# A change to a kernel

A Trainium2 kernel in raw Bass. Each change is traced through the code before it is run; then its result is given, and at the end why.

## The inputs

From the reference program:

~~~python
kernel_name = 'mk_xattn_ffn_d1_seqx_r4_8e1ab7'
~~~

The reference program's inputs, by name, type and shape:

~~~text
x: float32 [64, 256, 256]
ctx_1024: float32 [64, 120, 256]
L0_xattn_Wq: float32 [256, 256]
L0_xattn_bq: float32 [256]
L0_xattn_Wk: float32 [256, 256]
L0_xattn_bk: float32 [256]
L0_xattn_Wv: float32 [256, 256]
L0_xattn_bv: float32 [256]
L0_xattn_ln_gamma: float32 [256]
L0_xattn_ln_beta: float32 [256]
L0_ffn_gate_w: float32 [16, 256]
L0_ffn_expert_w: float32 [16, 256, 256]
L0_ffn_expert_b: float32 [16, 256]
~~~

## The kernel

This version passes the check below. Parts that the changes do not touch are left out, as marked.

~~~python
from contextlib import ExitStack
import concourse.bass as bass
from concourse import mybir
F32 = mybir.dt.float32
F32R = mybir.dt.float32r
BF16 = mybir.dt.bfloat16
I32 = mybir.dt.int32
U32 = mybir.dt.uint32
ALU = mybir.AluOpType
ACT = mybir.ActivationFunctionType
AX_X = mybir.AxisListType.X
P = 128
NB, S, D = 64, 256, 256
SC = 120
NH = 16
E = 16
NT = S // P
KC = D // P
# ... lines 19 to 21 left out
W0_COL, W1_COL, S_COL, ID_COL, POS_COL, RANK_COL, E0_COL, E1_COL = range(D, D + 8)
# ... lines 23 to 29 left out
ROWS = SPARE + BINS * P
# ... lines 31 to 40 left out
MIXED = PAIRS - BINS
# ... lines 42 to 48 left out
FIRST_FOLD, FOLD_STEPS = SUM_STEP + 2, 3
FIRST_HEAD = FIRST_FOLD + FOLD_STEPS
BIAS_STEPS = [FIRST_FOLD + FOLD_STEPS * g for g in range(GROUPS)]
# ... lines 52 to 57 stand in the diff
        self.c = c
    def __sub__(self, n):
        return Batch(self.c - n)
    def __add__(self, n):
        return Batch(self.c + n)
    def exists(self):
        return 0 <= self.c < NB
    def times(self, k, plus=0):
        return k * self.c + plus
    def uses(self, bufs, k):
        return k * (self.c // bufs + 1)
    def buf(self, bufs):
        return self.c % bufs
# ... lines 71 to 96 left out
def table_reader(nc, eng, table, column, max_val):
    regs = [eng.alloc_register(f"column{column}_{n}") for n in range(V)]
    def read(k, i):
        count = min(P - i * V, V) if isinstance(i, int) else V
        row = column * 2 + k
# ... lines 102 to 108 stand in the diff
    with ExitStack() as ctx:
        def sb(name, shape, dt=F32):
            return ctx.enter_context(nc.sbuf_tensor(name, shape, dt))
        def ps(name, shape, dt=F32):
            return ctx.enter_context(nc.psum_tensor(name, shape, dt))
        def sem(name):
            return ctx.enter_context(nc.semaphore(name))
        ident = sb("ident", [P, P])
# ... lines 117 to 119 left out
        before = sb("before", [P, P], BF16)
# ... lines 121 to 125 left out
        bin_base = sb("bin_base", [P, NT, 2, E])
        base_less = sb("base_less", [P, 2, E])
# ... lines 128 to 135 stand in the diff
        idle = sb("idle", [P, 2 * D], BF16)
        kv_bias = sb("kv_bias", [SC, 2 * D])
# ... lines 138 to 140 left out
        bq_sb = sb("bq_sb", [P, KC])
# ... lines 142 to 147 left out
        x_beta, x1 = [y[:, 8 * NT + 2 * NT * n:8 * NT + 2 * NT * (n + 1)].rearrange("p (b t) d -> p b t d", t=NT)
                      for n in range(2)]
# ... lines 150 to 160 stand in the diff
        st = sb("st", [P, 3, 2, NT, 3])
        lnv = sb("lnv", [P, 3, NT])
        rstd = sb("rstd", [P, 3, 2, NT])
        sigma = sb("sigma", [P, NT])
# ... lines 165 to 190 left out
        cut = sb("cut", [P, 2, BINS])
# ... lines 192 to 208 left out
        put_at = sb("put_at", [P, V], I32)
        row_head = sb("row_head", [P, RB, 2, KC, P], F32R)
# ... lines 211 to 217 stand in the diff
        ps_mg = ps("ps_mg", [P, 512])
        ps_att = ps("ps_att", [P, NT, D])
# ... lines 220 to 226 stand in the diff
        YB = len(ps_y)
        first_rt, first_y = [ps_rt[0], ps_rt[2]], [ps_y[0], ps_y[2]]
        ps_fold = ps_ht[:].rearrange("p c t n -> p (c t n)")
        s_wkv = [sem(f"kv_weights{c}_loaded") for c in range(KC)]
        s_wq = sem("query_weights_loaded")
# ... lines 232 to 235 left out
        s_ident = sem("identity_made")
        s_mask = sem("head_mask_made")
# ... lines 238 to 249 left out
        s_const = sem("pool_constants_made")
# ... lines 251 to 263 left out
        s_row = [sem(f"rows_scattered{n}") for n in range(4)]
        s_mv = [sem(f"moments{n}_ready") for n in range(3)]
# ... lines 266 to 288 stand in the diff
        s_topi = sem("top_indices_ready")
        s_gap = sem("gap_ready")
# ... lines 291 to 341 left out
        block = ctx.enter_context(nc.Block(no_gpsimd_drain=True))
        @block.sync
        def _(sp):
            def load(b):
                n = b.buf(4)
                if b.c >= 4:
                    sp.wait_ge(s_xb, (b - 4).times(1, 1))
                    sp.wait_ge(s_h, (b - 4).times(1, 1))
                    sp.wait_ge(s_crest, (b - 4).times(1, 1))
                sp.dma_start(x_sb[:, n], batch_of(x_v, b)).then_inc(s_x[n], 16)
                sp.dma_start(c_sb[:, n], batch_of(ctx_t, b)).then_inc(s_c[n], 16)
            load(Batch(0))
# ... lines 354 to 360 stand in the diff
            sp.dma_start(beta_sb[:], beta.partition_broadcast(P)).then_inc(s_beta, 16)
            sp.dma_start(gamma_sb[:], gamma.partition_broadcast(P)).then_inc(s_gamma, 16)
            sp.dma_start(wg[:], gate_t.rearrange("(c p) n -> p c n", p=P)).then_inc(s_wg, 16)
            sp.dma_start(be_in[:], be.rearrange("(p n) -> p n", p=P)).then_inc(s_be_in, 16)
            load(Batch(2))
            load(Batch(3))
            sp.dma_start(slab_sum.rearrange("p m j -> p (m j)"), we_slabs[0]).then_inc(s_slab0, 16)
            def prepare_experts(step):
# ... lines 369 to 371 left out
                for n in pieces(step - 4, 1):
                    sp.dma_start(we[:, :, piece(n)],
                                 we_t.rearrange("(c p) n -> p c n", p=P)[:, :, piece(n)]
                                 ).then_inc(s_we[n // (WE_PIECES // 2)], 16)
                if step in (LEAD - 4, LEAD - 3):
                    q = step - (LEAD - 4)
                    spare = bins[0][SPARE + 4 * q * P:SPARE + 4 * (q + 1) * P, :].rearrange("(j p) d -> p j d", p=P)
                    sp.dma_start(spare[:, :, 0:D], zeros[:, 0:D].unsqueeze(1).to_broadcast([P, 4, D])
                                 ).then_inc(s_init, 16)
                    sp.dma_start(spare[:, :, D:ROW], pad_facts[:, 1, 4 * q:4 * q + 4, :]).then_inc(s_init, 16)
                if step == 0:
                    sp.wait_ge(s_const, 2)
                    ends = bins[0][REGION:REGION + MIDDLES, :].rearrange("(r n) d -> n r d", n=REGION)[0:P]
                    sp.dma_start(ends[:, :, 0:D], zeros[:, 0:D].unsqueeze(1).to_broadcast([P, BINS, D])
                                 ).then_inc(s_init, 16)
                    sp.dma_start(ends[:, :, D:ROW], pad_facts[:, 0, BINS:2 * BINS, :]).then_inc(s_init, 16)
            def fill_second(n):
                rows1 = bins[1][n * FILL * P:(n + 1) * FILL * P, :].rearrange("(n p) d -> p n d", p=P)
                sp.dma_start(rows1[:, :, 0:2 * D], zeros[:].unsqueeze(1).to_broadcast([P, FILL, 2 * D])
# ... lines 391 to 393 left out
            def step(s):
                nxt = s + 4
# ... lines 396 to 402 left out
            for n in range(4):
                sp.wait_ge(s_row[n], 32 * (NB // 4))
# ... lines 405 to 441 left out
        @block.gpsimd
        def _(pool):
            steps = [0]
            def done(ins):
                steps[0] += 1
                ins.then_inc(s_step, 1)
                pool.wait_ge(s_step, steps[0])
            done(pool.memset(ident[:], 0.0))
            pool.affine_select(out=ident[:], in_=ident[:], compare_op=ALU.not_equal, fill=1.0, base=0,
                               pattern=[[-1, P]], channel_multiplier=1).then_inc(s_ident, 1)
# ... lines 452 to 458 left out
            def context_rest(b):
                pool.wait_ge(s_chead, b.times(1, 1))
                if b.c >= 2:
                    pool.wait_ge(s_pkv, (b - 2).times(1, 1))
                pool.tensor_tensor(c_rest[:, b.buf(2)], c_sb[:, b.buf(4)],
# ... lines 464 to 469 stand in the diff
            done(pool.affine_select(out=mask, in_=mask, compare_op=ALU.is_ge, fill=0.0, base=0,
                                    pattern=[[0, KC], [-G, P // G], [0, G]], channel_multiplier=1))
            pool.affine_select(out=mask, in_=mask, compare_op=ALU.is_ge, fill=0.0, base=G - 1,
                               pattern=[[0, KC], [G, P // G], [0, G]], channel_multiplier=-1).then_inc(s_mask, 1)
# ... lines 474 to 491 left out
            for o, sign in enumerate((1, -1)):
                done(pool.iota(steps_of[:, :, o], [[sign * REGION, BINS]], base=sign * REGION, channel_multiplier=0,
# ... lines 494 to 499 stand in the diff
            pool.iota(ids, [[S, 4], [1, NT]], base=0, channel_multiplier=NT).then_inc(s_const, 1)
            pool.wait_ge(s_beta, 16)
            def make_pads():
                pool.wait_ge(s_const, 1)
# ... lines 504 to 509 left out
                pool.iota(tile_facts.bitcast(I32)[:, :, ID_COL - D], [[P, TILES]], base=PAD_ID,
                          channel_multiplier=1).then_inc(s_const, 1)
            def add_slab(n):
# ... lines 513 to 516 left out
                pool.dma_start(slab_sum.rearrange("p m j -> p (m j)"), we_slabs[n], accum_op=ALU.add
                               ).then_inc(s_slab, 16)
            def add_bias(g):
# ... lines 520 to 524 left out
                pool.dma_start(we[:, :, group(g)],
                               be_dram[group(g)].partition_broadcast(P).unsqueeze(1).to_broadcast([P, KC, GROUP * D]),
# ... lines 527 to 530 left out
            def step(s):
                p = s - 1
                if p.exists():
                    pool.wait_ge(s_x1, p.times(NT, NT))
                if (s + 1).exists():
                    context_rest(s + 1)
                if s.exists():
                    n = s.buf(2)
                    pool.wait_ge(s_x[s.buf(4)], s.uses(4, 16))
# ... lines 540 to 545 left out
                if f.exists():
                    r = rows[:, f.buf(4)]
                    if f.c >= 4:
                        pool.wait_ge(s_row[f.buf(4)], (f - 4).uses(4, 32))
# ... lines 550 to 553 left out
                    if f.c < NB - 1:
                        pool.wait_ge(s_w0, f.times(1, 1))
                        pool.tensor_tensor(r[:, :, W1_COL], r[:, :, W0_COL], exps[:, :, E + 1], ALU.mult).then_inc(s_w1, 1)
# ... lines 557 to 563 left out
                    for t in range(NT):
                        pool.indirect_dma_start(
# ... lines 566 to 568 left out
                            in_offset=None).then_inc(s_row[f.buf(4)], 16)
# ... lines 570 to 594 left out
        @block.tensor
        def _(pe):
# ... lines 597 to 599 left out
            def start_ranks():
                pe.wait_ge(s_const, 1)
# ... lines 602 to 604 left out
            for _ in range(WARM_START):
                pe.matmul(ps_q[0][:], idle[:, 0:P], idle[:], start=True, stop=True)
            pe.wait_ge(s_ident, 1)
            def project_kv(s):
                pe.wait_ge(s_crest, s.times(1, 1))
                if s.c >= 1:
                    pe.wait_ge(s_kv, (s - 1).times(1, 1))
                for c in range(KC):
                    if s.c == 0:
                        pe.wait_ge(s_wkvr, c + 1)
                    head, rest = c_head[:, s.buf(2), c, :], c_rest[:, s.buf(2), c, :]
                    pe.matmul(ps_kv[0:SC, :], head, wkv_head[:, c, :], start=(c == 0), stop=False)
# ... lines 617 to 631 stand in the diff
                if b.c >= 1:
                    pe.wait_ge(s_ht, (b - 1).times(1, 1))
                if b.c >= 2:
                    pe.wait_ge(s_gfold, 1)
                for c in range(KC):
                    for t in range(NT):
                        mm = pe.transpose(ps_ht[:, c, t, :], h[:, b.buf(4), t, c * P:(c + 1) * P], ident[:])
# ... lines 639 to 661 stand in the diff
                    pe.wait_ge(s_h2t, (b - 1).times(1, 1))
                for c in range(KC):
# ... lines 664 to 681 stand in the diff
            def close_ranks(b):
                pe.wait_ge(s_pick, b.times(1, 1))
# ... lines 684 to 686 left out
            def rank_tokens(b):
                pe.wait_ge(s_oh, b.times(1, 1))
                if b.c >= 1:
                    close_ranks(b - 1)
                counted(0, before, b, 0)
                counted(1, ones_bf, b, 0)
                counted(1, before, b, 1).then_inc(s_prk, 1)
            def sum_gate_columns(b):
                pe.wait_ge(s_wg, 16)
                pe.wait_ge(s_ht, b.times(1, 1))
                for c in range(KC):
                    mm = pe.matmul(ps_fold[:, 0:E], minus_ones[:], wg[:, c, :], start=(c == 0), stop=(c == KC - 1))
                mm.then_inc(s_gsum, 1)
# ... lines 700 to 726 stand in the diff
            pe.wait_ge(s_found, 1)
            pe.transpose(ps_kv[0:4, 0:P], found[:].rearrange("p q c -> p (q c)"), ident[:]).then_inc(s_tt, 1)
            pe.wait_ge(s_new, 1)
            pe.matmul(ps_rank[:, 0:P], new_rows, ident[:], start=True, stop=True).then_inc(s_spread, 1)
            keep_warm(ps_q[0], WARM_LOADS)
            def transpose_tile(j, t, bank):
                for c in range(KC):
                    at = D + c * P
                    mm = pe.transpose(bank[:, t, c, :],
                                      row_in[:, 2 * (j % PAIRS) + t, at:at + P], ident[:])
                return mm
            def transpose_rows(k, i, j):
                pe.wait_ge(s_in[j % PAIRS], rows_loaded(k, i, j))
                mm = transpose_tile(j, 0, ps_rt[j % RB])
                if not mixed_pair(i, j):
                    mm = transpose_tile(j, 1, ps_rt[j % RB])
                mm.then_inc(s_prt, 1)
# ... lines 744 to 746 left out
            def offsets(k, i):
                at = places(k, i)
                if isinstance(i, int) and i == TRIPS - 1:
                    pe.load(expert_regs, expert_at[:])
                    at = at + [nc.snap(r, min_val=0, max_val=(E - 1) * D) for r in expert_regs]
                return at
            def products_with(j, t, columns, o):
                for c in range(KC):
# ... lines 755 to 758 left out
                    mm = pe.matmul(o, heads, we_rest[:, c, columns], start=False, stop=(c == KC - 1))
# ... lines 760 to 762 left out
            def products(k, i, j, at):
                pe.wait_ge(s_rt, pair_number(k, i, j) + 1)
                bank = ps_y[j % YB]
                if mixed_pair(i, j):
                    for o in range(2):
                        mm = products_with(j, 0, bass.ds(at[2 * j + o], D), bank[:, o, :])
                else:
                    products_tile(j, 0, at, bank)
                    mm = products_tile(j, 1, at, bank)
                mm.then_inc(s_py, 1)
            def first_pair(k, at, bank):
# ... lines 774 to 779 left out
                products_tile(0, 0, at, first_y[0]).then_inc(s_py0, 1)
                transpose_rows(k, 0, 1)
                pe.wait_ge(s_rt, pair_number(k, 0, 0) + 1)
                products_tile(0, 1, at, first_y[1]).then_inc(s_py, 1)
            def multiply(k, i):
                at = first_at if first_trip(i) else offsets(k, i)
                for j in range(PAIRS):
# ... lines 787 to 790 left out
                    if not (first_trip(i) and j == 0):
                        products(k, i, j, at)
# ... lines 793 to 797 left out
            for k in range(2):
# ... lines 799 to 802 left out
                first_pair(k, first_at, (ps_q[0], ps_rank)[k])
                expert_bodies(pe, multiply, k, peel_first=1, peel_last=1)
        @block.scalar
        def _(act):
# ... lines 807 to 809 left out
            def context_head(b):
                act.wait_ge(s_c[b.buf(4)], b.uses(4, 16))
                if b.c >= 2:
                    act.wait_ge(s_pkv, (b - 2).times(1, 1))
                act.activation(c_head[:, b.buf(2)], c_sb[:, b.buf(4)], ACT.Copy).then_inc(s_chead, 1)
            context_head(Batch(0))
            def inverse_root(n, b):
                act.wait_ge(s_mv[n], b.times(1, 1))
                act.activation(lnv[:, n, :], st[:, n, b.buf(2), :, 2], ACT.Ln, bias=eps[:, 0:1],
# ... lines 819 to 847 stand in the diff
                    r = rows[:, b.buf(4), t, :]
                    a = act.activation(r[:, 0:D], x1[:, b.buf(2), t, :], ACT.Identity, bias=r[:, S_COL:S_COL + 1])
                a.then_inc(s_h2, 1)
# ... lines 851 to 857 stand in the diff
                                       bias=nmr[:, t:t + 1], scale=rstd[:, 0, b.buf(2), t:t + 1])
# ... lines 859 to 896 stand in the diff
                if 0 <= g < GROUPS:
                    e = g * GROUP + n % GROUP
                    if n < GROUP:
                        act.wait_ge(s_fold[g % 2], 16 * (g // 2 + 1))
                        act.activation(we_head[:, :, expert(e)], we[:, :, expert(e)], ACT.Copy).then_inc(s_whead, 1)
                    else:
# ... lines 903 to 905 left out
                        act.activation(we_minus[:, :, expert(e % GROUP)], we_head[:, :, expert(e)].bitcast(F32),
                                       ACT.Copy, scale=-1.0).then_inc(s_wminus, 1)
            dense_steps(step, -1, NB + 3)
            for n in range(4):
                act.wait_ge(s_row[n], 32 * (NB // 4))
# ... lines 911 to 914 left out
            for t, landed in enumerate((s_in0, s_in[0])):
                at = nc.snap(first_regs[t], min_val=0, max_val=ROWS - P)
                act.dma_start(row_in[:, t, D:FULL], bins[0][bass.ds(at, P), :]).then_inc(landed, 16)
            def head_rows(k, i, j):
# ... lines 919 to 923 left out
                act.activation(row_head[:, j % RB, tiles], ps_rt[j % RB][:, tiles], ACT.Copy).then_inc(s_rhead, 1)
# ... lines 925 to 927 left out
            def weigh(k, i, j):
                act.wait_ge(s_py, pair_number(k, i, j) + 1)
                bank = ps_y[j % YB]
                if mixed_pair(i, j):
                    act.wait_ge(s_weights, k * BINS // 2 + (j - MIXED) // 2 + 1)
                    for o in range(2):
                        a = act.activation(bank[:, o, :], bank[:, o, :], ACT.Relu,
                                           scale=mixed_weights[:, o, j - MIXED:j - MIXED + 1])
# ... lines 936 to 939 left out
            def first_pairs(k):
# ... lines 941 to 944 left out
                act.activation(row_head[:, 0, 0], first_rt[0][:, 0], ACT.Copy).then_inc(s_rhead0, 1)
                act.wait_ge(s_prt, number + 1)
                act.activation(row_head[:, 0, 1], first_rt[1][:, 1], ACT.Copy).then_inc(s_rhead, 1)
# ... lines 948 to 966 left out
        def _(dve):
            dve.memset(eps[:], EPS).then_inc(s_zero, 1)
            dve.memset(idle[:].bitcast(U32), 0).then_inc(s_zero, 1)
            def moments(n, b, src):
                dve.bn_stats(st[:, n, b.buf(2)].rearrange("p t m -> p (t m)"),
                             src.rearrange("p t d -> p d t")).then_inc(s_mv[n], 1)
            def mean_shift(n, b):
                dve.wait_ge(s_rstd[n], b.times(1, 1))
                dve.scalar_tensor_tensor(out=nmr[:], in0=st[:, n, b.buf(2), :, 1], scalar=-1.0,
                                         in1=rstd[:, n, b.buf(2), :], op0=ALU.mult, op1=ALU.mult).then_inc(s_nmr[n], 1)
            def copy_scores(b):
                dve.wait_ge(s_pg, b.times(1, 1))
                if b.c >= 1:
                    dve.wait_ge(s_exp, (b - 1).times(1, 1))
                dve.tensor_tensor(scores, logits, rstd[:, 2, b.buf(2), :].unsqueeze(2).to_broadcast([P, NT, E]),
                                  ALU.mult).then_inc(s_sc, 1)
# ... lines 983 to 986 left out
            def score_gaps(b):
                dve.wait_ge(s_top, b.times(1, 1))
                dve.tensor_tensor(gaps[:], scores_top[:, :, 0:E + 2], top[:, :, 0:1].to_broadcast([P, NT, E + 2]),
                                  ALU.subtract).then_inc(s_gap, 1)
# ... lines 991 to 996 left out
            def mark_experts(b):
                dve.wait_ge(s_topi, b.times(1, 1))
                dve.tensor_tensor(onehot[:, b.buf(2)], iota_e[:].unsqueeze(1).unsqueeze(1).to_broadcast([P, NT, 2, E]),
                                  top_i[:, b.buf(2), :, 0:2].unsqueeze(3).to_broadcast([P, NT, 2, E]),
                                  ALU.is_equal).then_inc(s_oh, 1)
            def sum_exps(b):
                dve.wait_ge(s_exp, b.times(1, 1))
                dve.tensor_reduce(sums[:], exps[:, :, 0:E], AX_X, ALU.add).then_inc(s_sums, 1)
# ... lines 1005 to 1007 left out
            def first_weights(b):
                dve.wait_ge(s_inv, b.times(1, 1))
                dve.tensor_tensor(rows[:, b.buf(4), :, W0_COL], inverse[:], rstd[:, 2, b.buf(2), :],
                                  ALU.mult).then_inc(s_w0, 1)
            def second_weights(b):
                dve.wait_ge(s_w0, b.times(1, 1))
                r = rows[:, b.buf(4)]
                dve.tensor_tensor(r[:, :, W1_COL], r[:, :, W0_COL], exps[:, :, E + 1], ALU.mult).then_inc(s_w1, 1)
            def pick_ranks(b):
                dve.wait_ge(s_prk, b.times(1, 1))
                dve.tensor_tensor(picked[:], rank.rearrange("p t c e -> p (t c) e"),
                                  onehot[:, b.buf(2)].rearrange("p t c e -> p (t c) e"),
                                  ALU.mult).then_inc(s_pick, 1)
            def place(b):
                dve.wait_ge(s_pick, b.times(1, 1))
                if b.c >= 4:
                    dve.wait_ge(s_row[b.buf(4)], (b - 4).uses(4, 32))
                with nc.allow_low_precision(reason="one whole number of each sum is not zero"):
# ... lines 1026 to 1035 stand in the diff
                    dve.wait_ge(s_pm, (b - 1).times(1, 1))
                dve.tensor_tensor(kv[:].rearrange("p a d -> p (a d)"), ps_kv[0:SC, :], kv_bias[:],
                                  ALU.add).then_inc(s_kv, 1)
# ... lines 1039 to 1051 stand in the diff
            def finish_x1(b):
                dve.wait_ge(s_scaled, b.times(1, 1))
                dve.wait_ge(s_rstd[1], b.times(1, 1))
                dve.wait_ge(s_xb, b.times(1, 1))
                if b.c >= 2:
                    dve.wait_ge(s_h2, (b - 2).times(1, 1))
                for t in range(NT):
                    dve.scalar_tensor_tensor(out=x1[:, b.buf(2), t, :], in0=scaled[:, t, :],
# ... lines 1060 to 1068 stand in the diff
                dve.wait_ge(s_be_in, 16)
                dve.tensor_reduce(w_sums[:], slab_sum, AX_X, ALU.add).then_inc(s_wsum, 1)
                dve.wait_ge(s_wsum, 1)
                dve.tensor_tensor(be_less[:, 0], be_in[:], w_sums[:], ALU.subtract).then_inc(s_less, 1)
                dve.wait_ge(s_less, 1)
                dve.tensor_scalar(be_less[:, 1], be_less[:, 0], 1.0 / D, None, ALU.mult).then_inc(s_less, 1)
            def step(s):
                p, b, f, nxt = s - 1, s - 2, s - 3, s + 1
                if s.c == 0:
                    for c in range(KC):
# ... lines 1079 to 1081 left out
                        dve.tensor_tensor(wkv_rest[:, c, :], wkv[:, c, :], wkv_head[:, c, :].bitcast(F32),
                                          ALU.subtract).then_inc(s_wkvr, 1)
                if s.c == 1:
                    dve.wait_ge(s_gamma, 16)
                    dve.wait_ge(s_const, 1)
                if s.c == 2:
                    dve.wait_ge(s_wg, 16)
                    centre_gate()
                if s.c == SUM_STEP:
                    bias_less_sums()
# ... lines 1092 to 1139 stand in the diff
            def done(*ins):
                steps[0] += 1
                ins[-1].then_inc(s_tab, 1)
                dve.wait_ge(s_tab, steps[0])
# ... lines 1144 to 1152 left out
            done(dve.tensor_tensor(cnt_f[:], totals, base_less[:], ALU.subtract),
                 dve.tensor_tensor(cnt_i[:], totals, base_less[:], ALU.subtract))
# ... lines 1155 to 1157 left out
            done(dve.scalar_tensor_tensor(out=over[:], in0=tp[:, :, :, 0], scalar=-float(P), in1=many[:, :, :, 0],
                                          op0=ALU.mult, op1=ALU.add))
# ... lines 1160 to 1164 left out
            dve.tensor_scalar(sh[:, :, 0], ends[:, :, 0], -1.0, 1.0, ALU.mult, ALU.add)
            dve.scalar_tensor_tensor(out=sh[:, :, 1], in0=tp[:, 0, :, 1], scalar=-float(P), in1=ends[:, :, 1],
                                     op0=ALU.mult, op1=ALU.add)
# ... lines 1168 to 1189 left out
            dve.tensor_scalar(found[:, 1], found[:, 1], float(E - 1), float(D), ALU.min,
                              ALU.mult).then_inc(s_found, 1)
# ... lines 1192 to 1210 left out
            dve.tensor_tensor(mixed_at[:, 0], middles, cut[:, 0], ALU.subtract).then_inc(s_mixed, 1)
# ... lines 1212 to 1215 left out
            for these, limit in ((slice(0, P), ps_rank[:, 0:P]), (slice(P, TILES), last[:])):
                dve.scalar_tensor_tensor(out=bump[:, these], in0=limit, scalar=tile_no[:, 0:1], in1=own_bump[:, these],
                                         op0=ALU.is_le, op1=ALU.mult).then_inc(s_bump, 1)
            dve.wait_ge(s_bump, 2)
            def rest_rows(k, i, j):
                dve.wait_ge(s_rhead, pair_number(k, i, j) + 1)
                tiles = slice(0, 1 if mixed_pair(i, j) else 2)
                dve.tensor_tensor(row_rest[:, j % RB, tiles], ps_rt[j % RB][:, tiles],
                                  row_head[:, j % RB, tiles].bitcast(F32), ALU.subtract).then_inc(s_rt, 1)
# ... lines 1225 to 1257 left out
            def sum_rows(k, i, j):
                number = pair_number(k, i, j)
                dve.wait_ge(s_y, number + 1)
                if mixed_pair(i, j):
# ... lines 1262 to 1272 left out
                    at = dve.tensor_tensor(total, bank[:, 1, :], total, ALU.add)
                elif k == 0:
                    sum_tile(j, 0, ps_y[j % YB])
                    at = sum_tile(j, 1, ps_y[j % YB])
                else:
# ... lines 1278 to 1283 left out
                    at = dve.tensor_tensor(y[:, pair], out_of[:], row_in[:, pair, 0:D], ALU.add)
                at.then_inc(s_sum2, 1)
            def first_pairs(k):
# ... lines 1287 to 1291 left out
                for t, (headed, rested, count) in enumerate(((s_rhead0, s_rt0, k + 1), (s_rhead, s_rt, number + 1))):
                    dve.wait_ge(headed, count)
                    dve.tensor_tensor(row_rest[:, 0, t], first_rt[t][:, t], row_head[:, 0, t].bitcast(F32),
                                      ALU.subtract).then_inc(rested, 1)
# ... lines 1296 to 1313 left out
            def choice(k, i):
                if first_trip(i):
                    first_pairs(k)
                for j in range(4 if first_trip(i) else 0, PAIRS):
# ... lines 1318 to 1320 left out
                    elif k == 0 and j % 2 == 1:
# ... lines 1322 to 1328 left out
def kernel(**inputs):
# ... lines 1330 to 1333 left out
    c = np.ascontiguousarray
    arrays = {
# ... lines 1336 to 1342 stand in the diff
                      .reshape(SLABS, P, ROW_CHUNKS * D // SLABS)),
        "bkv": c(np.concatenate([g["bk"], g["bv"]])),
        "be": c(g["expert_b"].reshape(E * D)),
        "bq": c(g["bq"].reshape(KC, P).T),
        "gamma": c(g["ln_gamma"]),
        "beta": c(g["ln_beta"]),
# ... lines 1349 to 1353 left out
    build(nc, *args, out)
    r = run_bass_kernel_spmd(nc, [{f"in_{n}": a for n, a in arrays.items()}], core_ids=[0])
    return r.results[0]["out_rows"][0:TOK].reshape(NB, S, D)
~~~

## The check

Each version is built for the chip and then run in the instruction-level simulator with its race detector on. The run must end, and the outputs must be finite and agree with the reference within bounds. A version can fail by a data race, a semaphore race, a deadlock, NaN or inf, wrong values, a read of memory that it has not written, or a refusal by the build. The simulator fills memory that was never written with NaN and refuses most reads of bytes that still belong to an earlier tile.

## Change 1, to the kernel above

~~~diff
--- before.py
+++ after.py
@@ -52,6 +52,7 @@
 REST_STEPS = [FIRST_HEAD + 2 * GROUP * (g + 1) for g in range(GROUPS)]
 FILL_STEPS = [s for s in range(LEAD, NB - 1) if s not in BIAS_STEPS + REST_STEPS][-FILLS:]
 RB = 4
+QUAD = 32
 LOG_EXP_SET = 6
 class Batch:
     def __init__(self, c):
@@ -102,7 +103,7 @@
         eng.load(regs[0:count], table[row:row + 1, bass.ds(i * V, count)])
         return [nc.snap(r, min_val=0, max_val=max_val[k]) for r in regs[0:count]]
     return read
-def build(nc, x, ctx_t, wkv_t, wq_t, gate_t, we_t, we_slabs, bkv, be, bq, gamma, beta, out):
+def build(nc, x, ctx_t, wkv_t, wq_rows, gate_t, we_t, we_slabs, bkv, be, bq, gamma, beta, out):
     bins = [nc.dram_tensor("bins0", [ROWS, ROW], F32, kind="Internal").ap(),
             nc.dram_tensor("bins1", [BUMP + TILES * P, FULL], F32, kind="Internal").ap()]
     be_dram = nc.dram_tensor("be_dram", [E * D], F32, kind="Internal").ap()
@@ -128,8 +129,13 @@
         expert_at = sb("expert_at", [1, E], I32)
         eps = sb("eps", [P, 1])
         wq = sb("wq", [P, KC, D])
+        wq_sums = sb("wq_sums", [P, KC])
+        wq_shift = sb("wq_shift", [P, 2, KC])
+        ident_bf = sb("ident_bf", [P, P], BF16)
         wg = sb("wg", [P, KC, E])
-        wg_centred = sb("wg_centred", [P, KC, E])
+        wg_centred = sb("wg_centred", [P, KC, QUAD])
+        add_halves = sb("add_halves", [P, NT, E])
+        logits_t = sb("logits_t", [P, P])
         we = sb("we", [P, KC, E * D])
         we_head = sb("we_head", [P, KC, E * D], F32R)
         we_rest = we[:].bitcast(F32R)
@@ -150,11 +156,10 @@
         c_sb = sb("c_sb", [P, 4, KC, SC])
         c_head = sb("c_head", [P, 2, KC, SC], F32R)
         c_rest = sb("c_rest", [P, 2, KC, SC], F32R)
-        h_t = sb("h_t", [P, KC, NT, P])
+        h_t = sb("h_t", [P, 2, KC, NT, P])
         kv = sb("kv", [SC, 2, D])
-        q_t = sb("q_t", [P, KC, NT, P])
+        mix = sb("mix", [P, KC, D])
         kvm = sb("kvm", [P, KC, P])
-        att = sb("att", [P, NT, D])
         scaled = sb("scaled", [P, NT, D])
         rows = sb("rows", [P, 4, NT, ROW])
         h2_t = sb("h2_t", [P, KC, NT, P])
@@ -211,7 +216,7 @@
         row_rest = sb("row_rest", [P, RB, 2, KC, P], F32R)
         wkv_head, wkv_rest = [b[:].rearrange("p b t c n -> p (b t c n)")[:, 0:KC * 2 * D]
                               .rearrange("p (c n) -> p c n", c=KC) for b in (row_head, row_rest)]
-        new_rows = q_t[:, 0, 0, :]
+        new_rows = mix[:, 0, 0:P]
         ps_ht = ps("ps_ht", [P, KC, NT, P])
         ps_kv = ps("ps_kv", [P, 2 * D])
         ps_q = [ps(f"ps_q{n}", [P, 512]) for n in range(KC)]
@@ -220,7 +225,9 @@
         ps_h2t = ps("ps_h2t", [P, KC, NT, P])
         ps_rank = ps("ps_rank", [P, 512])
         ktv = ps_mg[:, 0:D]
-        logits = ps_mg[:, D:D + NT * E].rearrange("p (t e) -> p t e", e=E)
+        ps_mix = ps_q[0][:].rearrange("p (c n) -> p c n", c=KC)
+        logits = ps_q[1][:, 0:NT * E].rearrange("p (t e) -> p t e", e=E)
+        ps_lt = ps_q[1][:, D:D + P]
         rank = ps_rank[:, 0:NT * 2 * E].rearrange("p (t c e) -> p t c e", t=NT, e=E)
         ps_rt = [ps_ht, ps_h2t] + [b[:].rearrange("p (t c n) -> p t c n", t=2, c=KC) for b in (ps_mg, ps_rank)]
         ps_y = [ps_att] + [b[:].rearrange("p (t d) -> p t d", t=2) for b in (ps_q[1], ps_kv, ps_q[0])]
@@ -266,23 +273,27 @@
         s_ln = [sem(f"log_var{n}_ready") for n in range(3)]
         s_rstd = [sem(f"rstd{n}_ready") for n in range(3)]
         s_nmr = {0: sem("shift0_ready"), 2: sem("shift2_ready")}
+        s_sigma = sem("sigma_ready")
         s_h = sem("h_ready")
         s_pht = sem("h_transposed")
         s_ht = sem("h_t_copied")
         s_pkv = sem("kv_projected")
         s_kv = sem("kv_copied")
-        s_pq = sem("q_projected")
-        s_q = sem("q_copied")
+        s_wqs = sem("query_weight_sums_step")
+        s_wqc = sem("query_weights_centred")
+        s_pmix = sem("mix_multiplied")
+        s_mix = sem("mix_copied")
         s_pm = sem("ktv_multiplied")
         s_m = sem("ktv_masked")
         s_patt = sem("attention_multiplied")
-        s_att = sem("attention_residual_ready")
         s_scaled = sem("scaled_ready")
         s_xb = sem("x_beta_ready")
         s_x1 = sem("x1_tile_ready")
         s_h2 = sem("h2_ready")
         s_ph2t = sem("h2_transposed")
         s_h2t = sem("h2_t_copied")
+        s_pgt = sem("logit_halves_ready")
+        s_lt = sem("logit_halves_copied")
         s_pg = sem("logits_ready")
         s_sc = sem("scores_copied")
         s_top = sem("top_values_ready")
@@ -354,7 +365,7 @@
             wkv_of = wkv_t.rearrange("(c p) n -> p c n", p=P)
             for c in range(KC):
                 sp.dma_start(wkv[:, c, :], wkv_of[:, c, :]).then_inc(s_wkv[c], 16)
-            sp.dma_start(wq[:], wq_t.rearrange("(c p) n -> p c n", p=P)).then_inc(s_wq, 16)
+            sp.dma_start(wq[:], wq_rows.rearrange("(c p) n -> p c n", p=P)).then_inc(s_wq, 16)
             load(Batch(1))
             sp.dma_start(bq_sb[:], bq).then_inc(s_wq, 16)
             sp.dma_start(kv_bias[:], bkv.partition_broadcast(SC)).then_inc(s_bkv, 16)
@@ -464,6 +475,8 @@
                                    c_head[:, b.buf(2)].bitcast(F32),
                                    ALU.subtract).then_inc(s_crest, 1)
             context_rest(Batch(0))
+            pool.wait_ge(s_ident, 1)
+            done(pool.tensor_copy(ident_bf[:], ident[:]))
             G = D // NH
             mask = head_mask[:].rearrange("p c (g j) -> p c g j", j=G)
             done(pool.memset(head_mask[:], SCALE))
@@ -494,6 +507,10 @@
                                allow_small_or_imprecise_dtypes=True))
             done(pool.tensor_scalar(base_less[:], bin_base[:, 0], float(1 - P), None, ALU.add))
             done(pool.memset(scan[:, :, :, 0:E // 2], 0.0))
+            done(pool.memset(wg_centred[:, :, E:QUAD], 0.0))
+            pool.wait_ge(s_ident, 1)
+            quads = ident[:].rearrange("p (t c e) -> p t c e", t=NT, c=KC)
+            done(pool.tensor_tensor(add_halves[:], quads[:, :, 0, 0:E], quads[:, :, 1, 0:E], ALU.add))
             done(pool.iota(id_step[:], [[0, NT]], base=4 * S, channel_multiplier=0))
             done(pool.memset(rows[:, :, :, D:ROW], 0.0))
             ids = rows[:].bitcast(I32)[:, :, :, ID_COL]
@@ -617,15 +634,28 @@
                     pe.matmul(ps_kv[0:SC, :], head, wkv_rest[:, c, :], start=False, stop=False)
                     mm = pe.matmul(ps_kv[0:SC, :], rest, wkv_head[:, c, :], start=False, stop=(c == KC - 1))
                 mm.then_inc(s_pkv, 1)
-            def attend(b):
-                pe.wait_ge(s_q, b.times(2, 2))
+            def make_mix(b):
+                if b.c == 0:
+                    pe.wait_ge(s_wqc, KC)
                 pe.wait_ge(s_m, b.times(1, 1))
                 if b.c >= 1:
-                    pe.wait_ge(s_att, (b - 1).times(1, 1))
+                    pe.wait_ge(s_mix, (b - 1).times(1, 1))
+                for n in range(KC):
+                    for c in range(KC):
+                        block = ps_mix[:, n, c * P:(c + 1) * P]
+                        if n == c:
+                            pe.matmul(block, ident_bf[:], ident_bf[:], start=True, stop=False)
+                        mm = pe.matmul(block, wq[:, c, n * P:(n + 1) * P], kvm[:, c, :], start=(n != c), stop=True)
+                mm.then_inc(s_pmix, 1)
+            def attend(b):
+                pe.wait_ge(s_mix, b.times(1, 1))
+                pe.wait_ge(s_ht, b.times(1, 1))
+                if b.c >= 1:
+                    pe.wait_ge(s_scaled, (b - 1).times(1, 1))
                 for t in range(NT):
                     for c in range(KC):
-                        mm = pe.matmul(ps_att[:, t, c * P:(c + 1) * P], q_t[:, c, t, :], kvm[:, c, :],
-                                       start=True, stop=True)
+                        mm = pe.matmul(ps_att[:, t, :], h_t[:, b.buf(2), c, t, :], mix[:, c, :],
+                                       start=(c == 0), stop=(c == KC - 1))
                 mm.then_inc(s_patt, 1)
             def transpose_h(b):
                 pe.wait_ge(s_h, b.times(1, 1))
@@ -639,23 +669,12 @@
                 mm.then_inc(s_pht, 1)
             def multiply_ktv(b):
                 pe.wait_ge(s_kv, b.times(1, 1))
-                if b.c >= 3:
-                    pe.wait_ge(s_sc, (b - 3).times(1, 1))
+                if b.c >= 1:
+                    pe.wait_ge(s_m, (b - 1).times(1, 1))
                 for c in range(KC):
                     mm = pe.matmul(ktv[:, c * P:(c + 1) * P], kv[:, 0, c * P:(c + 1) * P],
                                    kv[:, 1, c * P:(c + 1) * P], start=True, stop=True)
                 mm.then_inc(s_pm, 1)
-            def project_q(b, dc):
-                if dc == 0:
-                    if b.c == 0:
-                        pe.wait_ge(s_wq, 32)
-                    pe.wait_ge(s_ht, b.times(1, 1))
-                if b.c >= 1:
-                    pe.wait_ge(s_q, (b - 1).times(2, dc + 1))
-                for c in range(KC):
-                    mm = pe.matmul(ps_q[dc][:, 0:S], wq[:, c, dc * P:(dc + 1) * P], h_t[:, c, :, :],
-                                   start=(c == 0), stop=(c == KC - 1))
-                mm.then_inc(s_pq, 1)
             def transpose_h2(b):
                 pe.wait_ge(s_h2, b.times(1, 1))
                 if b.c >= 1:
@@ -664,18 +683,24 @@
                     for t in range(NT):
                         mm = pe.transpose(ps_h2t[:, c, t, :], rows[:, b.buf(4), t, c * P:(c + 1) * P], ident[:])
                 mm.then_inc(s_ph2t, 1)
-            def gate(b):
+            def gate_halves(b):
                 pe.wait_ge(s_h2t, b.times(1, 1))
-                pe.wait_ge(s_m, (b + 2).times(1, 1) if (b + 2).exists() else NB)
-                if b.c >= NB - 2:
-                    pe.wait_ge(s_sc, b.c)
-                elif b.c == 0:
+                if b.c >= 1:
+                    pe.wait_ge(s_lt, (b - 1).times(1, 1))
+                    pe.wait_ge(s_sc, (b - 1).times(1, 1))
+                else:
                     pe.wait_ge(s_gfold, 1)
+                    pe.wait_ge(s_const, 1)
                 for t in range(NT):
                     for c in range(KC):
-                        mm = pe.matmul(logits[:, t, :], h2_t[:, c, t, :], wg_centred[:, c, :],
-                                       start=(c == 0), stop=(c == KC - 1))
-                mm.then_inc(s_pg, 1)
+                        at = (t * KC + c) * QUAD
+                        mm = pe.matmul(ps_lt[at:at + QUAD, :], wg_centred[:, c, :], h2_t[:, c, t, :],
+                                       start=True, stop=True, tile_position=(0, at))
+                mm.then_inc(s_pgt, 1)
+            def gate(b):
+                pe.wait_ge(s_lt, b.times(1, 1))
+                pe.matmul(logits.rearrange("p t e -> p (t e)"), logits_t[:], add_halves[:].rearrange("p t e -> p (t e)"),
+                          start=True, stop=True).then_inc(s_pg, 1)
             def counted(t, weights, b, of):
                 return pe.matmul(rank[:, t, :, :], weights[:], onehot[:, b.buf(2), of, :, :],
                                  start=False, stop=False, skip_group_check=True)
@@ -700,27 +725,30 @@
             def step(s):
                 draining = s.c >= NB
                 if (s - 1).exists():
-                    attend(s - 1)
+                    make_mix(s - 1)
+                if s.exists():
+                    transpose_h(s)
                 if draining:
                     keep_warm(ps_kv, WARM_ATTEND if s.c == NB else WARM_GATE)
-                if s.exists():
-                    transpose_h(s)
-                    project_kv(s)
-                    project_q(s, 0)
                 if (s - 3).exists():
-                    rank_tokens(s - 3)
+                    gate(s - 3)
                 if (s - 2).exists():
                     transpose_h2(s - 2)
                     if draining:
                         keep_warm(ps_kv, WARM_H2)
                 if s.exists():
+                    project_kv(s)
+                if (s - 3).exists():
+                    rank_tokens(s - 3)
+                if (s - 1).exists():
+                    attend(s - 1)
+                if s.exists():
                     multiply_ktv(s)
-                    project_q(s, 1)
                 if s.c == 1:
                     sum_gate_columns(s)
                     start_ranks()
                 if (s - 2).exists():
-                    gate(s - 2)
+                    gate_halves(s - 2)
             dense_steps(step, 0, NB + 3)
             close_ranks(Batch(NB - 1)).then_inc(s_end, 1)
             keep_warm(ps_q[0], WARM_TABLE)
@@ -819,29 +847,18 @@
                                scale=1.0 / D).then_inc(s_ln[n], 1)
                 act.wait_ge(s_ln[n], b.times(1, 1))
                 if n == 2:
-                    act.activation(sigma[:], lnv[:, n, :], ACT.Exp, scale=0.5)
+                    act.activation(sigma[:], lnv[:, n, :], ACT.Exp, scale=0.5).then_inc(s_sigma, 1)
                 act.activation(rstd[:, n, b.buf(2), :], lnv[:, n, :], ACT.Exp, scale=-0.5).then_inc(s_rstd[n], 1)
-            def copy_q(b, dc):
-                act.wait_ge(s_pq, b.times(2, dc + 1))
-                if dc == 0 and (b.c >= 1):
+            def copy_mix(b):
+                act.wait_ge(s_pmix, b.times(1, 1))
+                if b.c >= 1:
                     act.wait_ge(s_patt, (b - 1).times(1, 1))
-                if b.c == 0:
-                    act.wait_ge(s_wq, 32)
-                act.activation(q_t[:, dc, :, :].rearrange("p t n -> p (t n)"), ps_q[dc][:, 0:S], ACT.Identity,
-                               bias=bq_sb[:, dc:dc + 1]).then_inc(s_q, 1)
+                act.activation(mix[:], ps_mix, ACT.Copy).then_inc(s_mix, 1)
             def gate_exps(b):
                 act.wait_ge(s_gap, b.times(1, 1))
                 if b.c >= 1:
                     act.wait_ge(s_w1, (b - 1).times(1, 1))
                 act.activation(exps[:], gaps[:], ACT.Exp).then_inc(s_exp, 1)
-            def shift_of_x1(b):
-                act.wait_ge(s_rstd[2], b.times(1, 1))
-                if b.c >= 4:
-                    act.wait_ge(s_row[b.buf(4)], (b - 4).uses(4, 32))
-                for t in range(NT):
-                    a = act.activation(rows[:, b.buf(4), t, S_COL:S_COL + 1], st[:, 2, b.buf(2), t, 1:2], ACT.Identity,
-                                       bias=sigma[:, t:t + 1], scale=-1.0)
-                a.then_inc(s_nmr[2], 1)
             def shift_x1(b):
                 act.wait_ge(s_nmr[2], b.times(1, 1))
                 for t in range(NT):
@@ -851,7 +868,6 @@
             def normalise_x(b):
                 act.wait_ge(s_nmr[0], b.times(1, 1))
                 if b.c >= 4:
-                    act.wait_ge(s_att, (b - 4).times(1, 1))
                     act.wait_ge(s_pht, (b - 4).times(1, 1))
                 for t in range(NT):
                     a = act.activation(h[:, b.buf(4), t, :], x_sb[:, b.buf(4), t, :], ACT.Identity,
@@ -859,38 +875,42 @@
                 a.then_inc(s_h, 1)
             def copy_h_t(b):
                 act.wait_ge(s_pht, b.times(1, 1))
+                if b.c >= 2:
+                    act.wait_ge(s_patt, (b - 2).times(1, 1))
+                act.activation(h_t[:, b.buf(2)], ps_ht[:], ACT.Copy, bias=1.0).then_inc(s_ht, 1)
+            def copy_logit_halves(b):
+                act.wait_ge(s_pgt, b.times(1, 1))
                 if b.c >= 1:
-                    act.wait_ge(s_pq, (b - 1).times(2, 2))
-                act.activation(h_t[:], ps_ht[:], ACT.Copy).then_inc(s_ht, 1)
+                    act.wait_ge(s_pg, (b - 1).times(1, 1))
+                act.activation(logits_t[:], ps_lt, ACT.Copy).then_inc(s_lt, 1)
             def copy_h2_t(b):
                 act.wait_ge(s_ph2t, b.times(1, 1))
                 if b.c >= 1:
-                    act.wait_ge(s_pg, (b - 1).times(1, 1))
+                    act.wait_ge(s_pgt, (b - 1).times(1, 1))
                 act.activation(h2_t[:], ps_h2t[:], ACT.Copy).then_inc(s_h2t, 1)
             def step(s):
                 p, b, f, nxt = s - 1, s - 2, s - 3, s + 1
-                if b.exists():
-                    inverse_root(2, b)
+                if p.exists():
+                    copy_mix(p)
                 if s.exists():
                     copy_h_t(s)
                 if s.c == 0:
                     context_head(Batch(1))
                 if b.exists():
-                    shift_of_x1(b)
-                    shift_x1(b)
+                    copy_h2_t(b)
+                    inverse_root(2, b)
                 if nxt.exists():
                     inverse_root(0, nxt)
+                if b.exists():
+                    shift_x1(b)
                 if f.exists():
                     gate_exps(f)
+                if nxt.exists():
+                    normalise_x(nxt)
                 if p.exists():
                     inverse_root(1, p)
                 if b.exists():
-                    copy_h2_t(b)
-                if s.exists():
-                    copy_q(s, 0)
-                    copy_q(s, 1)
-                if nxt.exists():
-                    normalise_x(nxt)
+                    copy_logit_halves(b)
                 if s.exists() and (s + 2).exists():
                     context_head(s + 2)
                 g, n = divmod(s.c - FIRST_HEAD, 2 * GROUP)
@@ -1026,10 +1046,6 @@
                     dve.tensor_reduce(rows[:, b.buf(4), :, POS_COL:RANK_COL + 1].bitcast(I32),
                                       picked[:].rearrange("p (t c) e -> p t c e", t=NT), AX_X, ALU.add,
                                       apply_absolute_value=True).then_inc(s_pos, 1)
-            def add_attention(b):
-                dve.wait_ge(s_patt, b.times(1, 1))
-                dve.wait_ge(s_h, b.times(1, 1))
-                dve.tensor_tensor(att[:], ps_att[:], h[:, b.buf(4)], ALU.add).then_inc(s_att, 1)
             def add_kv_bias(b):
                 dve.wait_ge(s_pkv, b.times(1, 1))
                 if b.c >= 1:
@@ -1039,13 +1055,13 @@
             def mask_ktv(b):
                 dve.wait_ge(s_pm, b.times(1, 1))
                 if b.c >= 1:
-                    dve.wait_ge(s_patt, (b - 1).times(1, 1))
+                    dve.wait_ge(s_pmix, (b - 1).times(1, 1))
                 dve.tensor_tensor(kvm[:].rearrange("p c n -> p (c n)"), ktv,
                                   head_mask[:].rearrange("p c n -> p (c n)"), ALU.mult).then_inc(s_m, 1)
             def scale(b):
                 dve.wait_ge(s_mv[1], b.times(1, 1))
                 for t in range(NT):
-                    i = dve.scalar_tensor_tensor(out=scaled[:, t, :], in0=att[:, t, :],
+                    i = dve.scalar_tensor_tensor(out=scaled[:, t, :], in0=ps_att[:, t, :],
                                                  scalar=st[:, 1, b.buf(2), t, 1:2], in1=gamma_sb[:],
                                                  op0=ALU.subtract, op1=ALU.mult)
                 i.then_inc(s_scaled, 1)
@@ -1060,9 +1076,26 @@
                                              scalar=rstd[:, 1, b.buf(2), t:t + 1],
                                              in1=x_beta[:, b.buf(2), t, :], op0=ALU.mult,
                                              op1=ALU.add).then_inc(s_x1, 1)
+            def shift_of_x1(b):
+                dve.wait_ge(s_sigma, b.times(1, 1))
+                if b.c >= 4:
+                    dve.wait_ge(s_row[b.buf(4)], (b - 4).uses(4, 32))
+                dve.tensor_tensor(rows[:, b.buf(4), :, S_COL], sigma[:], st[:, 2, b.buf(2), :, 1],
+                                  ALU.subtract).then_inc(s_nmr[2], 1)
+            def centre_queries():
+                dve.wait_ge(s_wq, 32)
+                dve.tensor_reduce(wq_sums[:], wq[:], AX_X, ALU.add).then_inc(s_wqs, 1)
+                dve.wait_ge(s_wqs, 1)
+                dve.tensor_tensor(wq_shift[:, 0], bq_sb[:], wq_sums[:], ALU.subtract).then_inc(s_wqs, 1)
+                dve.wait_ge(s_wqs, 2)
+                dve.tensor_scalar(wq_shift[:, 1], wq_shift[:, 0], 1.0 / D, None, ALU.mult).then_inc(s_wqs, 1)
+                dve.wait_ge(s_wqs, 3)
+                for c in range(KC):
+                    dve.tensor_scalar(wq[:, c, :], wq[:, c, :], wq_shift[:, 1, c:c + 1], None,
+                                      ALU.add).then_inc(s_wqc, 1)
             def centre_gate():
                 dve.wait_ge(s_gsum, 1)
-                dve.scalar_tensor_tensor(out=wg_centred[:], in0=ps_fold[:, 0:E].unsqueeze(1).to_broadcast([P, KC, E]),
+                dve.scalar_tensor_tensor(out=wg_centred[:, :, 0:E], in0=ps_fold[:, 0:E].unsqueeze(1).to_broadcast([P, KC, E]),
                                          scalar=1.0 / D, in1=wg[:], op0=ALU.mult, op1=ALU.add).then_inc(s_gfold, 1)
             def bias_less_sums():
                 dve.wait_ge(s_slab, 16 * (SLABS - 1))
@@ -1092,48 +1125,44 @@
                 if b.exists():
                     dve.wait_ge(s_x1, b.times(NT, NT))
                     moments(2, b, x1[:, b.buf(2)])
-                if f.exists():
-                    copy_scores(f)
                 if nxt.exists():
                     dve.wait_ge(s_x[nxt.buf(4)], nxt.uses(4, 16))
                     moments(0, nxt, x_sb[:, nxt.buf(4)])
                 if f.exists():
+                    copy_scores(f)
                     dve.wait_ge(s_sc, f.times(1, 1))
                     top_values(f)
-                if f.exists():
                     dve.wait_ge(s_top, f.times(1, 1))
                     top_indices(f)
                     score_gaps(f)
-                if p.exists():
-                    add_attention(p)
-                if f.exists():
                     mark_experts(f)
-                if p.exists():
-                    dve.wait_ge(s_att, p.times(1, 1))
-                    moments(1, p, att)
+                if b.exists():
+                    shift_of_x1(b)
+                if nxt.exists():
+                    mean_shift(0, nxt)
                 if s.exists():
                     if s.c == 0:
                         dve.wait_ge(s_bkv, 16)
                     add_kv_bias(s)
-                if nxt.exists():
-                    mean_shift(0, nxt)
+                if s.c == 0:
+                    centre_queries()
                 if f.exists():
                     pick_ranks(f)
-                if p.exists():
-                    scale(p)
-                if f.exists():
                     sum_exps(f)
-                if s.exists():
-                    if s.c == 0:
-                        dve.wait_ge(s_mask, 1)
-                    mask_ktv(s)
-                if f.exists():
                     invert_sums(f)
                     place(f)
                     first_weights(f)
                 if f.c == NB - 1:
                     second_weights(f)
                 if p.exists():
+                    dve.wait_ge(s_patt, p.times(1, 1))
+                    moments(1, p, ps_att)
+                if s.exists():
+                    if s.c == 0:
+                        dve.wait_ge(s_mask, 1)
+                    mask_ktv(s)
+                if p.exists():
+                    scale(p)
                     finish_x1(p)
             dense_steps(step, -1, NB + 3)
             steps = [0]
@@ -1336,7 +1365,7 @@
         "x": c(g["x"].reshape(TOK, D)),
         "ctx_t": c(g["ctx_1024"].transpose(0, 2, 1).reshape(NB, KC, P, SC).transpose(0, 2, 1, 3)),
         "wkv_t": c(np.concatenate([g["Wk"].T, g["Wv"].T], axis=1)),
-        "wq_t": c(g["Wq"].T),
+        "wq_rows": c(g["Wq"]),
         "gate_t": c(g["gate_w"].T),
         "we_t": c(g["expert_w"].transpose(2, 0, 1).reshape(D, E * D)),
         "we_slabs": c(g["expert_w"].reshape(P, ROW_CHUNKS, SLABS, D // SLABS).transpose(2, 0, 1, 3)
~~~

### Trace

1. The hunks, in order.
- `QUAD = 32`; the `build` argument becomes `wq_rows`.
- SBUF: `wq_sums`, `wq_shift`, `ident_bf`, `add_halves`, `logits_t` are added. `wg_centred` grows to 32 columns, `h_t` gets two buffers, `mix` replaces `q_t`, and `att` goes.
- `new_rows` moves to `mix[:, 0, 0:P]`.
- PSUM: `ps_mix` is on bank `ps_q[0]`; `logits` and `ps_lt` are on bank `ps_q[1]`, columns 0-31 and 256-383.
- Semaphores: `s_sigma`, `s_wqs`, `s_wqc`, `s_pmix`, `s_mix`, `s_pgt`, `s_lt` come; `s_pq`, `s_q`, `s_att` go.
- SP: `wq` loads from `wq_rows`.
- Pool: copy to `ident_bf`; memset of `wg_centred[:, :, E:QUAD]`; `add_halves`.
- PE: `make_mix`, a new `attend`, `gate_halves` and `gate`; `project_q` goes; the step is reordered.
- ACT: `copy_mix`, `copy_logit_halves`; `copy_h_t` has `bias=1.0`; `shift_of_x1` leaves; the step is reordered.
- DVE: `shift_of_x1` and `centre_queries` come; `add_attention` goes; `moments(1)` and `scale` read `ps_att`; the step is reordered.
- Host: `Wq` is passed untransposed.

2. Does the query algebra hold? `wq[:, c, :]` holds row c*128+p of Wq. `wq_sums` is its row sum, and `wq_shift[:, 1]` is (bq - sum)/256, added to all 256 elements of the row. `h_t` holds h+1, and h has row mean 0 after normalisation. (Wq + s)(h + 1) = Wq h + sum + 256 s = Wq h + bq. The bias is folded correctly.

3. Does `mix` have the right blocks? `wq[:, c, n*P:(n+1)*P]` as stationary gives input block n on the output partitions, and `kvm[:, c, :]` gives value columns c*128 onward, so `ps_mix[:, n, c*P:(c+1)*P]` is right. When n == c the identity opens the group and the product adds with `start=False`. At (0,1) `start=True` clears the bank's bits, but (0,0) has already finished, and (1,1) opens and closes without interruption. `attend` then yields h + 1 + attention. The constant 1 vanishes when `scale` subtracts the row mean. Values close.

4. Who orders the write of `ident_bf` before PE reads it? Pool's `done(pool.tensor_copy(ident_bf[:], ident[:]))` waits for completion before the mask work. That ends in `s_mask`; DVE waits `s_mask` before `mask_ktv(0)`, which gives `s_m` = 1, and `make_mix(0)` waits for that. Ordered.

5. Are `wg_centred` columns 16-31 and `add_halves` ready? Both precede the iota that gives the `s_const` increment `make_pads` and `start_ranks` wait on, and both use `done`. `gate_halves(0)` waits `s_const` 1 and `s_gfold` 1. DVE writes only columns 0:16, disjoint from Pool's. Ordered.

6. Is the gate layout legal and right? `at` takes 0, 32, 64, 96; each output has 32 partitions at its own column tile, with K = 128 and `tile_position=(0, at)`. The Trainium skill's TensorE page ties the column tile to the output's start partition, and this matches. `add_halves[(t,c,e'), (t,e)]` is 1 where e' = e, so the second matmul sums both halves. The padded rows are finite zeros.

7. Can ACT, DVE and PE collide on bank `ps_q[1]`? ACT reads `ps_lt` after `s_pgt`; PE writes `logits` after `s_lt`; DVE reads after `s_pg`; `gate_halves(b)` waits `s_lt` and `s_sc` for b-1. One engine at a time. For the later `ps_y[1]` use, `close_ranks(63)` waits `s_pick` 64, which DVE signals after it has waited for `s_sc` 64. Closed.

8. First trips of the new orders. At s = 0, ACT runs `copy_h_t(0)` after PE's `transpose_h(0)`, which needs `s_h` = 1 from ACT's `normalise_x(0)` in step -1. PE continues with `project_kv(0)` and `multiply_ktv(0)`, with DVE's `add_kv_bias(0)` between, then DVE's `mask_ktv(0)`. At s = 1, PE does `make_mix(0)`, ACT `copy_mix(0)`, PE `attend(0)`, and DVE `moments(1)`, `mask_ktv(1)`, `scale(0)`, `finish_x1(0)`. PE's `attend(0)` precedes `multiply_ktv(1)` and DVE waits for them in that same order, so this moves.

9. s = 2, b = 0. The ACT step is now: `copy_mix(1)`, `copy_h_t(2)`, then `copy_h2_t(b)`, `inverse_root(2, b)`, `inverse_root(0, nxt)`, then `shift_x1(b)`. What does `copy_h2_t(0)` need? `act.wait_ge(s_ph2t, b.times(1, 1))`, so `s_ph2t` ≥ 1. The increment is `mm.then_inc(s_ph2t, 1)` in PE's `transpose_h2(0)`, and that begins with `pe.wait_ge(s_h2, b.times(1, 1))`, so `s_h2` ≥ 1.

10. Who raises `s_h2`? In the printed code only `a.then_inc(s_h2, 1)`, in ACT's `shift_x1(0)`, which fills `rows[:, 0, t, 0:D]`, exactly what `transpose_h2(0)` reads. That call stands later on ACT's own stream than the wait of step 9. Could an earlier step have run `shift_x1(0)`? It runs only with b = s - 2 = 0, so only at s = 2. Could PE transpose earlier? `transpose_h2` has no other call, and its `s_h2` wait is unconditional.

11. Is there a second barrier in the same place? `shift_x1(0)` waits `s_nmr[2]`, which DVE's `shift_of_x1(0)` raises after `s_sigma`, and `s_sigma` comes from ACT's `inverse_root(2, 0)`, also placed after the blocked `copy_h2_t(0)`. DVE stops at `s_sigma` ≥ 1 as well. The cycle is ACT on `s_ph2t`, PE on `s_h2`, DVE on `s_sigma`. In the old order `shift_x1(b)` came before `copy_h2_t(b)`, so it was absent there. The omitted body of `dense_steps` cannot reverse calls inside one `step`.

12. Remaining places. `h_t` is double buffered: `copy_h_t(b)` waits `s_patt` for b-2, and `attend(b-2)` is its last reader. `mix` is rewritten after `s_patt` of b-1. `kvm` is rewritten after `s_pmix` of b-1. `ps_att` is rewritten after `s_scaled` of b-1, and DVE's `moments(1)` precedes `scale`, which waits `s_mv[1]`. `keep_warm(ps_kv, ...)` at s = 64 follows `make_mix(63)`, whose `s_m` wait covers the last `ps_kv` read. No race is found before s = 2.

13. Weighing. The values and the new bank sharing hold. The ACT order is certain to block on every schedule at the first batch reaching the h2 stage, long before any output. A build refusal, such as of `ACT.Copy` with an immediate bias, is a weaker risk: the ScalarE page gives scale and bias as immediates to ACTIVATE. The forecast is a deadlock: ACT waits for a transpose of rows that ACT itself has yet to write.

Verdict before the run: it deadlocks (chance of passing: 3 in 100).

### Result

The version deadlocked.

~~~text
DeadlockException: Deadlock detected!
simulate(): machine quiescent with 27 timeline(s) still parked — deadlock:
  core 0 I-11098: parked on SemWait { wait: SyncWait { sync_type: semaphore, id: 175, ant_name: Some("h2_transposed"), wait_mode: sem_ge_imm, wait_value: Some(1), wait_reg: None }, receive_overhead_ns: 8 }
  core 0 I-14308: parked on SemWait { wait: SyncWait { sync_type: semaphore, id: 158, ant_name: Some("sigma_ready"), wait_mode: sem_ge_imm, wait_value: Some(1), wait_reg: None }, receive_overhead_ns: 7 }
[cut]
~~~

## Trying a fix

Step 10 found it, with step 11: the wait for 1 on `h2_transposed` is ACT's in `copy_h2_t(0)`, placed before `shift_x1(0)`; the wait for 1 on `sigma_ready` is DVE's in `shift_of_x1(0)`. The list of 27 timelines is cut.

~~~diff
--- before.py
+++ after.py
@@ -898,5 +898,4 @@
                     context_head(Batch(1))
                 if b.exists():
-                    copy_h2_t(b)
                     inverse_root(2, b)
                 if nxt.exists():
@@ -904,4 +903,5 @@
                 if b.exists():
                     shift_x1(b)
+                    copy_h2_t(b)
                 if f.exists():
                     gate_exps(f)
~~~

ACT now raises `s_sigma` and `s_h2` before it waits for `s_ph2t`, so PE's transpose can run. The copy still precedes `copy_logit_halves(b)`, whose `s_pgt` needs `s_h2t`. PE's `transpose_h2(b)` needs nothing that ACT does later in the step, so no new cycle appears. No buffer or count changes. The remaining risk is a fault hidden behind the first one: a race in the new bank sharing, or the immediate bias of `ACT.Copy` in `copy_h_t`. Chance of passing: 85 in 100.

The patched version passed the check.

The pass confirms that the new ACT order clears the deadlock and the check finds no second fault behind it; the patched version was not run on a chip. The patch cures the fault and adds no wait. It gives up only the change's early place for `copy_h2_t(b)`, ahead of the roots and the shift. Placing the call just before `copy_logit_halves(b)` would, by the code, break the cycle too; no run tested that.

## Why change 1 failed

The rule is from the code: an engine cannot pass a wait whose increment depends on its own later instruction. Before the change, ACT's step ran `shift_x1(b)` ahead of `copy_h2_t(b)`, so the rows were written before ACT waited for their transpose.

A chip would hang too (not run): the Trainium skill's page on debugging hangs names unsatisfiable semaphore waits as a cause.

The trace in hindsight. The forecast was right. Steps 9 and 10 decided it, and step 11 predicted that DVE would park on `s_sigma`. Step 11's three-engine cycle is real too: `shift_x1(0)` first waits for `s_nmr[2]` from DVE, and DVE waits for `s_sigma` from ACT. The shortest cycle has two members, ACT and PE, through ACT's own order of calls. The run started, so step 13's doubt about a build refusal over `ACT.Copy` with `bias=1.0` is settled. The patched version keeps the algebra of steps 2 and 3, the gate layout of step 6 and the bank sharing of step 7, and it passed the simulator. Step 11 leaned on the left-out `dense_steps` only to say that it cannot reverse calls within one `step`.

To carry over. When calls are reordered inside one engine's step, follow each moved wait back through the other engines and check that no increment it needs comes from a call now placed later on the same engine.
